# A change to a kernel

A Trainium2 kernel in raw Bass. Each change is traced through the code before it is run; then its result is given, and at the end why.

## The inputs

The reference program's inputs, by name, type and shape:

~~~text
x: float32 [8, 256, 256]
ctx_1024: float32 [8, 256, 256]
mask_BxS2_ff1: float32 [8, 256]
g_xattn: float32 [2]
g_ffn: float32 [2]
L0_ffn_Wg: float32 [256, 16]
L0_ffn_bg: float32 [16]
L0_ffn_W1: float32 [16, 256, 1024]
L0_ffn_b1: float32 [16, 1024]
L0_ffn_W2: float32 [16, 1024, 256]
L0_ffn_b2: float32 [16, 256]
L1_xattn_wq: float32 [256, 256]
L1_xattn_wk: float32 [256, 256]
L1_xattn_wv: float32 [256, 256]
L1_xattn_ln_gamma: float32 [256]
L1_xattn_ln_beta: float32 [256]
L1_xattn_dense_w: float32 [256, 256]
L1_xattn_dense_b: float32 [256]
L1_ffn_rn_g: float32 [256]
L1_ffn_rn_b: float32 [256]
L1_ffn_router_w: float32 [8, 256]
L1_ffn_router_b: float32 [8]
L1_ffn_ln_g: float32 [8, 256]
L1_ffn_ln_b: float32 [8, 256]
L1_ffn_w1: float32 [8, 256, 1024]
L1_ffn_b1: float32 [8, 1024]
L1_ffn_w2: float32 [8, 1024, 256]
L1_ffn_b2: float32 [8, 256]
~~~

## The kernel

This version passes the check below. Parts that the changes do not touch are left out, as marked.

~~~python
from contextlib import ExitStack
import numpy as np
import concourse.bass as bass
from concourse import mybir
F32, BF16, I32 = mybir.dt.float32, mybir.dt.bfloat16, mybir.dt.int32
ACT = mybir.ActivationFunctionType
ALU = mybir.AluOpType
AX = mybir.AxisListType
P = 128
B, S, D = 8, 256, 256
NT = B * S // P
H, DH = 16, 16
HU = 8
# ... lines 14 to 19 left out
class Unit:
    def __init__(self, c, reg=None):
        self.c, self.reg = c, reg
    def __add__(self, d):
        return Unit(self.c + d, self.reg)
    def __sub__(self, d):
        return Unit(self.c - d, self.reg)
    def times(self, a, b=0):
        return a * self.c + b if self.reg is None else self.reg * (4 * a) + (a * self.c + b)
    def over4(self, a, b=0):
        return a * (self.c // 4) + b if self.reg is None else self.reg * a + (a * (self.c // 4) + b)
    def tile(self):
        return 2 * (self.c // 2) if self.reg is None else self.reg * 4 + 2 * (self.c // 2)
    def turn(self, m, a):
        k = a * (self.c // m + 1)
        return k if self.reg is None else self.reg * (a * (4 // m)) + k
    def mod(self, m):
        return self.c % m
    def valid(self):
        return self.reg is not None or 0 <= self.c < NU
    def prepared(self):
        return self.reg is not None or 0 <= self.c <= NU
    def splits(self):
        if self.reg is None and self.c in SPLIT_AT:
            return [Unit(u) for u in SPLIT_AT[self.c]]
        return [self + 2] if (self + 2).prepared() else []
# ... lines 46 to 49 left out
        if e.engine in TICKS:
# ... lines 51 to 62 left out
def over_units(e, step, first=-2, last=NU + 2):
    for n in range(first, LOOP_FROM):
# ... lines 65 to 68 left out
    for n in range(LOOP_FROM + 4 * LOOPS, last + 1):
        step(Unit(n))
def attention(nc, top, a, K):
# ... lines 72 to 74 left out
    with ExitStack() as ctx:
# ... lines 76 to 122 left out
        def sync(e):
            def load(dst, src, i, s):
                t0, t1 = GROUPS[i]
                e.dma_start(dst[:, t0:t1, :], src.rearrange("b (c p) d -> p (b c) d", p=P)[:, t0:t1, :]).then_inc(s[i], 16)
            load(x_sb, x, 0, s_x)
            load(ctx_sb, ctx_in, 0, s_cx)
            e.dma_start(gates[:, 0:2], g_x.rearrange("(a n) -> a n", a=1).to_broadcast([P, 2])).then_inc(s_g, 16)
            e.dma_start(gates[:, 4:6], g_f.rearrange("(a n) -> a n", a=1).to_broadcast([P, 2])).then_inc(s_g, 16)
            load(ctx_sb, ctx_in, 1, s_cx)
            lin.load_kv(e)
            load(x_sb, x, 1, s_x)
            load(ctx_sb, ctx_in, 2, s_cx)
            load(x_sb, x, 2, s_x)
            load(ctx_sb, ctx_in, 3, s_cx)
# ... lines 137 to 144 left out
            def read_heads(u):
# ... lines 146 to 148 left out
                for r0, f0, nf in ((0, 0, 3), (3 * DH, 1, 2), (5 * DH, 2, 1)):
                    for s, dst in ((0, q6), (1, k6)):
                        ff = (0, 3 - f0) if s == 0 else (f0, 3)
                        e.dma_start(dst[r0:r0 + DH * nf, u.mod(4), :, :],
                                    scr[u.mod(4), ff[0]:ff[1], :, :, s, :].rearrange("f d h t -> (f d) h t")
                                    ).then_inc(s_q6[u.mod(4)], 16)
            def step(n):
                if n.reg is None and n.c == 13:
                    route.load(e, a)
# ... lines 158 to 166 left out
                elif n.reg is None and n.c == -1:
# ... lines 168 to 171 left out
                    load(x_sb, x, 3, s_x)
                    load(x_sb, x, 4, s_x)
                elif n.reg is None and n.c == 0:
                    read_heads(Unit(3))
                    load(ctx_sb, ctx_in, 4, s_cx)
                elif n.reg is None and n.c == 1:
                    lin.load(e)
# ... lines 179 to 189 left out
        def pool(e):
# ... lines 191 to 207 left out
            for m in (identf, ident):
                e.affine_select(out=m[:], in_=m[:], compare_op=ALU.not_equal, fill=1.0, base=0,
                                pattern=[[-1, P]], channel_multiplier=1).then_inc(s_cst, 1)
            e.affine_select(out=low[:], in_=low[:], compare_op=ALU.is_ge, fill=NEG, base=0,
                            pattern=[[-1, P]], channel_multiplier=1).then_inc(s_cst, 1)
            e.affine_select(out=upp[:], in_=upp[:], compare_op=ALU.is_ge, fill=NEG, base=0,
                            pattern=[[1, P]], channel_multiplier=-1).then_inc(s_cst, 1)
# ... lines 215 to 242 left out
            def step(n):
                first = n.reg is None and n.c < 0
# ... lines 245 to 273 left out
                if not first and not (n.reg is None and n.c == 1):
                    for u in n.splits():
                        split(u)
                if (n + 2).prepared() and not first and not (n.reg is None and n.c == 0):
# ... lines 278 to 300 left out
            e.affine_select(out=K["tri"][:], in_=K["tri"][:], compare_op=ALU.is_gt, fill=0.0, base=0,
                            pattern=[[1, P]], channel_multiplier=-1).then_inc(s_zr, 1)
# ... lines 303 to 305 left out
        def scalar(e):
# ... lines 307 to 367 left out
            def step(n):
                m, u = n - 2, n + 2
                first = n.reg is None and n.c < 0
                if first:
# ... lines 372 to 380 left out
                elif not first:
# ... lines 382 to 393 left out
                if u.prepared() and not first and not (n.reg is None and n.c in (0, 1)):
# ... lines 395 to 403 left out
        def vector(e):
# ... lines 405 to 428 left out
            def norm(m, g):
# ... lines 430 to 433 left out
                e.scalar_tensor_tensor(on[:].rearrange("p c (h d) -> p (c h) d", d=DH),
                                       O[:, 0:S].rearrange("p (a w) -> p a w", w=32)[:, :, 0:DH],
                                       gates[:, 2:3],
                                       rz[:].rearrange("p c (h o) -> p (c h) o", o=1).to_broadcast([P, 8, DH]),
# ... lines 438 to 528 left out
        def tensor(e):
# ... lines 530 to 545 left out
            def pass1(n, h):
# ... lines 547 to 550 left out
                for c in range(2):
                    dst = S1[h % 2]
                    e.matmul(dst[:, c, :], q6[0:KR, r, h, P * c:P * c + P], k6[0:KR, r, h, :], start=True, stop=True)
                    o = 1 - c
                    i = e.matmul(dst[:, c, P * o:P * o + P], ident[:], (low if c == 0 else upp)[:],
# ... lines 556 to 647 left out
FF = 1024
NJ = FF // P
E0, CAP = 16, P
E1 = 8
TOK = B * S
PAIRS = 2 * TOK // P
SLOTS = PAIRS + E1 - 1
SKIP = 1 << 16
def clear_rows(e, table, K):
    for i in range(table.shape[0] // 1024):
        e.dma_start(table[i * 1024:(i + 1) * 1024, :].rearrange("(p c) d -> p c d", p=P),
                    K["zeros"][:].unsqueeze(1).to_broadcast([P, 8, D])).then_inc(K["s_zero"], 16)
        K["n_zero"] += 16
class RowNorm:
# ... lines 662 to 668 left out
    def take(self, e, first, end):
        for t in range(first, end):
# ... lines 671 to 686 left out
class Router:
    def __init__(self, sb, K):
        self.K = K
        self.wg, self.bg = sb("b_wg", [P, 2, E0], F32), sb("b_bg", [P, E0], F32)
        self.b1r, self.iw = sb("b_b1r", [P, P], F32), sb("b_iw", [P, E0], F32)
    def stage(self, sem, norm):
# ... lines 693 to 695 left out
        flat = self.K["w1"][:].rearrange("p n k f -> p n (k f)")
# ... lines 697 to 700 left out
    def load(self, e, a):
        e.dma_start(self.wg[:], a["L0_ffn_Wg"].rearrange("(k p) e -> p k e", p=P)).then_inc(self.s_par, 16)
        e.dma_start(self.bg[:], a["L0_ffn_bg"].rearrange("(o n) -> o n", o=1).to_broadcast([P, E0])).then_inc(self.s_par, 16)
        e.dma_start(self.b1r[:], a["L0_ffn_b1"].rearrange("e (j i) -> (e j) i", i=P)).then_inc(self.s_par, 16)
    def normalise(self, e, first, end):
        e.wait_ge(self.norm.s_nm, 1 + max(g for g, (t0, _) in enumerate(NORM_GROUPS) if t0 <= first))
        for t in range(first, end):
            e.tensor_scalar(self.xn[:, t, :], self.K["x"][:, t, :], self.norm.rstd[:, t:t + 1], self.norm.nmr[:, t:t + 1],
                            ALU.mult, ALU.add).then_inc(self.s_ln, 1)
    def normalise_scalar(self, e, first, end):
        e.wait_ge(self.norm.s_nm, 1 + max(g for g, (t0, _) in enumerate(NORM_GROUPS) if t0 <= first))
        for t in range(first, end):
# ... lines 713 to 746 left out
def first_max(c, e, lg, ne, mx, w, wm, oh, iw):
    sh = [P, NT, ne]
    c(e.tensor_reduce(mx, lg, axis=AX.X, op=ALU.max))
    c(e.tensor_tensor(w, lg, mx.unsqueeze(2).to_broadcast(sh), ALU.is_equal))
    c(e.tensor_tensor(w, w, iw, ALU.mult))
    c(e.tensor_reduce(wm, w, axis=AX.X, op=ALU.max))
    c(e.tensor_tensor(oh, w, wm.unsqueeze(2).to_broadcast(sh), ALU.is_equal))
def keep_clock(e, bank, K, n):
    for _ in range(n):
        e.matmul(bank, K["onesb"][:], K["onesb"][:, 0:1].to_broadcast([P, bank.shape[1]]), start=True, stop=True)
def prefix_counts(e, counts, oh, ne, tri, ones):
    i = e.matmul(counts.rearrange("p t e -> p (t e)"), tri[:], oh[:].rearrange("p t e -> p (t e)"),
                 start=True, stop=True)
    for t in range(NT - 1):
        n = NT - 1 - t
        i = e.matmul(counts[:, t + 1:NT, :], ones[:], oh[:, t:t + 1, :].to_broadcast([P, n, ne]),
# ... lines 763 to 768 left out
def tile_banks(nc, ctx, pre):
    ps = lambda n, s: ctx.enter_context(nc.psum_tensor(pre + n, s, F32))
    HP, T = [ps(f"HP{i}", [P, NJ, P]) for i in range(2)], [ps(f"T{i}", [P, 512]) for i in range(2)]
    return HP, [ps(f"Y{i}", [P, 512]) for i in (1, 0)][::-1], T
def expert_tiles(nc, sem, pre, K, tiles, rows_dram, y_dram, table, func, cols, load, load_small, side, head, banks):
    w1, w2, s_w1, s_w2, ready = K["w1"], K["w2"], K["s_w1"], K["s_w2"], K["w_ready"]
    WR = len(s_w1)
    GR, YR = 8, 4
    AHEAD = GR - 2
    with ExitStack() as ctx:
# ... lines 779 to 785 left out
        HP, Y, T = banks
        states = [t[:] for t in T] + [HP[i // 2][:, i % 2 * 4:i % 2 * 4 + 4, :].rearrange("p a b -> p (a b)") for i in range(4)]
        turned, product = [t[:, 0:D] for t in T], [HP[1][:, 4 * i:4 * i + 4, :].rearrange("p a b -> p (a b)") for i in range(2)]
        s_rw = [sem(f"{pre}rw{i}") for i in range(GR)]
# ... lines 790 to 795 left out
        with nc.Block() as block:
            @block.sync
            def _(e):
# ... lines 799 to 804 left out
                def weights(n, second):
                    if ready <= n < tiles:
                        if second:
                            load(e, Unit(n), 1, w2[:, n % WR], s_w2[n % WR], lambda: wait(e, s_d, n - WR + 1))
                        else:
                            load(e, Unit(n), 0, w1[:, n % WR], s_w1[n % WR], lambda: wait(e, s_hp, 2 * (n - WR) + 2))
# ... lines 811 to 813 left out
                e.wait_ge(s_rw[1], 16)
                head.late(e)
                for n in range(tiles):
                    weights(n + (WR - 1), False)
                    weights(n + (WR - 2), True)
                    if n + 2 < tiles:
                        small(n + 2)
                e.wait_ge(s_h, 2 * tiles)
                for r in range(YR):
                    e.wait_ge(s_st[r], landed(tiles - 1 - (tiles - 1 - r) % YR, YR))
                side.load_rows(e)
            @block.tensor
            def _(e):
                def turn_rows(n):
                    wait(e, s_rw[n % GR], landed(n, GR))
                    wait(e, s_te, n - 1)
                    for k in range(2):
                        i = e.transpose(T[n % 2][:, P * k:P * k + P], rows[:, n % GR, P * k:P * k + P], K["identf"][:])
                    i.then_inc(s_t, 1)
                def up(n):
                    r = n % 2
                    wait(e, s_te, n + 1)
                    wait(e, s_w1[n % WR], landed(n, WR))
                    for j in range(NJ):
                        if j % 4 == 0:
                            wait(e, s_h, 2 * (n - 2) + j // 4 + 1)
                        for k in range(2):
                            i = e.matmul(HP[r][:, j, :], w1[:, n % WR, k, P * j:P * j + P], rT[:, r, k, :],
# ... lines 842 to 844 left out
                def down(n):
                    r = n % 2
                    wait(e, s_w2[n % WR], landed(n, WR))
                    wait(e, s_y, n - 1)
                    for j in range(NJ):
                        if j % 4 == 0:
                            wait(e, s_h, 2 * n + j // 4 + 1)
                        i = e.matmul(Y[r][:, 0:D], hT[:, r, j, :], w2[:, n % WR, j, :], start=(j == 0), stop=(j == NJ - 1))
# ... lines 853 to 855 left out
                turn_rows(0)
                for n in range(tiles + 1):
                    if n < tiles:
# ... lines 859 to 861 left out
                    if n + 1 < tiles:
                        turn_rows(n + 1)
# ... lines 864 to 868 left out
                e.wait_ge(s_y, tiles - 1)
                keep_clock(e, Y[0][:], K, 4)
            @block.scalar
            def _(e):
                head.scalar(e)
                side.scalar_head(e, turned, product)
                for n in range(tiles):
# ... lines 876 to 887 left out
            def _(e):
# ... lines 889 to 903 left out
                for n in range(tiles + 1):
                    if n + 1 < tiles:
# ... lines 906 to 911 left out
            def _(e):
                def fetch(n):
                    r = n % GR
                    wait(e, s_t, n - GR + 1)
                    e.indirect_dma_start(rows[:, r], None, rows_dram, bass.IndirectOffsetOnAxis(ap=table[:, n, 0:1], axis=0),
                                         bounds_check=TOK - 1, oob_is_err=False).then_inc(s_rw[r], 16)
                def store(n):
                    wait(e, s_y, n + 1)
                    e.indirect_dma_start(y_dram, bass.IndirectOffsetOnAxis(ap=table[:, n, 1:2], axis=0), yo[:, n % YR],
# ... lines 921 to 925 left out
                for n in range(tiles + 1):
                    if n + AHEAD < tiles:
# ... lines 928 to 931 left out
                for r in range(YR):
                    e.wait_ge(s_st[r], 16 * ((tiles - 1 - r) // YR + 1))
def top2_tiles(nc, sem, K, table, cols, load, load_small, out, s_gt, head, banks):
    w1, w2, s_w1, s_w2, ready = K["w1"], K["w2"], K["s_w1"], K["s_w2"], K["w_ready"]
    WR, tiles = len(s_w1), SLOTS
    GR, YR = 8, 4
    AHEAD = GR - 2
    with ExitStack() as ctx:
# ... lines 940 to 946 left out
        HP, Y, T = banks
        s_rw = [sem(f"e1_rw{i}") for i in range(GR)]
        s_in = [sem(f"e1_in{i}") for i in range(4)]
        s_b2 = [sem(f"e1_b2{i}") for i in range(4)]
        s_g = [sem(f"e1_g{i}") for i in range(4)]
        s_os = [sem(f"e1_os{i}") for i in range(YR)]
        s_t, s_te, s_hp, s_h, s_d, s_b, s_y, s_z = (sem("e1_" + n) for n in ("t", "te", "hp", "h", "d", "b", "y", "z"))
        def landed(n, ring):
            return 16 * (n // ring + 1)
        with nc.Block() as block:
            @block.sync
            def _(e):
                def small(n):
                    r = n % 4
                    wait(e, s_h, 2 * (n - 4) + 2)
                    wait(e, s_te, n - 3)
                    wait(e, s_b, n - 3)
                    load_small(e, Unit(n), col[:, r], s_in[r], b2b[:, r], s_b2[r])
                def weights(n, second):
                    if ready <= n < tiles:
                        if second:
                            load(e, Unit(n), 1, w2[:, n % WR], s_w2[n % WR], lambda: wait(e, s_d, n - WR + 1))
                        else:
                            load(e, Unit(n), 0, w1[:, n % WR], s_w1[n % WR], lambda: wait(e, s_hp, 2 * (n - WR) + 2))
                head.sync(e)
# ... lines 972 to 977 stand in the diff
                    if n + 2 < tiles:
                        small(n + 2)
            @block.tensor
            def _(e):
                def turn_rows(n):
                    wait(e, s_rw[n % GR], landed(n, GR))
                    wait(e, s_te, n - 1)
                    for k in range(2):
                        i = e.transpose(T[n % 2][:, P * k:P * k + P], rows[:, n % GR, P * k:P * k + P], K["identf"][:])
                    i.then_inc(s_t, 1)
                def up(n):
                    r = n % 2
# ... lines 990 to 995 stand in the diff
                            i = e.matmul(HP[r][:, j, :], w1[:, n % WR, k, P * j:P * j + P], rT[:, r, k, :],
                                         start=(k == 0), stop=(k == 1))
                        if j % 4 == 3:
                            i.then_inc(s_hp, 1)
                def down(n):
                    r = n % 2
                    wait(e, s_w2[n % WR], landed(n, WR))
                    wait(e, s_b, n - 1)
                    for j in range(NJ):
                        if j % 4 == 0:
                            wait(e, s_h, 2 * n + j // 4 + 1)
                        i = e.matmul(Y[r][:, 0:D], hT[:, r, j, :], w2[:, n % WR, j, :], start=(j == 0), stop=(j == NJ - 1))
# ... lines 1008 to 1019 stand in the diff
            def _(e):
                head.scalar(e)
                for n in range(tiles):
                    r = n % 2
                    wait(e, s_in[n % 4], landed(n, 4))
                    wait(e, s_d, n - 1)
                    for j in range(NJ):
                        if j % 4 == 0:
                            wait(e, s_hp, 2 * n + j // 4 + 1)
                        i = e.activation(hT[:, r, j, :], HP[r][:, j, :], ACT.Gelu, bias=col[:, n % 4, j:j + 1])
                        if j % 4 == 3:
                            i.then_inc(s_h, 1)
            @block.vector
            def _(e):
                def evac(n):
                    r = n % 2
                    wait(e, s_t, n + 1)
                    wait(e, s_hp, 2 * (n - 2) + 2)
                    wait(e, s_in[n % 4], landed(n, 4))
                    for k in range(2):
# ... lines 1040 to 1056 left out
                for n in range(tiles + 1):
                    if 1 <= n < tiles - 1:
# ... lines 1059 to 1062 left out
            def _(e):
                outs = out.rearrange("b s d -> (b s) d")
                by = lambda n, i: bass.IndirectOffsetOnAxis(ap=table[:, n, i:i + 1], axis=0)
                def fetch(n):
                    r = n % GR
                    wait(e, s_t, n - GR + 1)
                    e.indirect_dma_start(rows[:, r], None, K["rows"], by(n, 0), bounds_check=TOK - 1, oob_is_err=False
                                         ).then_inc(s_rw[r], 16)
                def fetch_gate(n):
                    wait(e, s_y, n - 3)
                    e.indirect_dma_start(gate[:, n % 4], None, K["gate2"], by(n, 1), bounds_check=2 * TOK - 1, oob_is_err=False
                                         ).then_inc(s_g[n % 4], 16)
                def add_rows(n):
# ... lines 1076 to 1078 left out
                    e.indirect_dma_start(outs, by(n, 2), yo[:, n % YR], None, bounds_check=TOK - 1, oob_is_err=False,
# ... lines 1080 to 1087 left out
                fetch_gate(1)
                for n in range(tiles + 1):
                    if n + AHEAD < tiles:
                        fetch(n + AHEAD)
                    if n + 2 < tiles:
                        fetch_gate(n + 2)
                    if n >= 1:
                        add_rows(n - 1)
                for r in range(YR):
                    e.wait_ge(s_os[r], 16 * ((tiles - 1 - r) // YR + 1))
def number_rows(e, place, part, ttile, k, s):
    for dst, pattern, base, mul in ((place, [[1, P]], 0, 0), (part, [[0, NT]], 0, 1), (ttile, [[1, NT]], k * NT, 0)):
        e.iota(dst[:], pattern=pattern, base=base, channel_multiplier=mul, allow_small_or_imprecise_dtypes=True).then_inc(s, 1)
def store_rows(e, rows_dram, src, s, groups=range(NT // GT), ready=None):
    for g in groups:
        if ready is not None:
            ready(g)
        e.dma_start(rows_dram.rearrange("(t p) d -> p t d", p=P)[:, GT * g:GT * g + GT, :], src[:, GT * g:GT * g + GT, :]
                    ).then_inc(s, 16)
def mark_places(e, oh_pos, pos, place, s):
    for t in range(NT):
# ... lines 1109 to 1114 stand in the diff
    else:
        e.tensor_tensor(rhs[:, :, 2, :], rhs[:, :, 0, :], token_tile.unsqueeze(2).to_broadcast([P, NT, rhs.shape[3]]),
                        ALU.mult).then_inc(s, 1)
def list_products(e, lists, oh_pos, rhs, first, last, s, marked):
    for t in range(NT):
# ... lines 1120 to 1125 stand in the diff
    used, part, tile = (lists[:, n * i:n * i + n] for i in range(3))
    c(e.tensor_copy(f[:, 0, :], part))
    c(e.scalar_tensor_tensor(f[:, 0, :], tile, float(P), f[:, 0, :], ALU.mult, ALU.add))
    c(e.tensor_copy(ii, f[:, 0, :]))
    e.tensor_scalar(table[:, :, 0], ii, TOK - 1, None, ALU.bitwise_and).then_inc(s_tab, 1)
    c(e.scalar_tensor_tensor(f[:, 1, :], used, -float(SKIP), f[:, 0, :], ALU.mult, ALU.add))
    e.tensor_scalar(table[:, :, 1], f[:, 1, :], float(SKIP), None, ALU.add).then_inc(s_tab, 1)
def switch_layer(nc, sem, a, K, before):
    gates, route = K["gates"], K["route"]
    with ExitStack() as ctx:
        sb = lambda n, s, d: ctx.enter_context(nc.sbuf_tensor("b_" + n, s, d))
        gk = K["gk0"]
        table = sb("table", [P, E0, 2], I32)
        b1T = sb("b1T", [P, E0 * NJ], F32)
        s_b1, s_rt, s_sc, s_sd = (sem("b_" + n) for n in ("b1", "rt", "sc", "scaled"))
        lin = K["lin"]
        lin.place(ctx, nc)
        with ExitStack() as c2:
            sb2 = lambda n, s, d: c2.enter_context(nc.sbuf_tensor("b_" + n, s, d))
            lg, w, ex = (sb2(n, [P, NT, E0], F32) for n in ("lg", "w", "ex"))
            oh = sb2("oh", [P, NT, E0], BF16)
            place = sb2("place", [P, P], BF16)
            part, ttile = sb2("part", [P, NT], F32), sb2("ttile", [P, NT], F32)
            ohp = sb2("ohp", [P, NT, P], BF16)
            rhs = sb2("rhs", [P, NT, 3, E0], BF16)
            lf = sb2("lf", [P, 2, E0], F32)
            li = sb2("li", [P, E0], I32)
            t1 = sb2("t1", [P, 8, NT], F32)
            banks = tile_banks(nc, c2, "e0_")
            HP, (L, C), TT = banks
# ... lines 1156 to 1159 left out
            s_cn, s_ex, s_r2, s_io, s_tab, s_oh = (sem("b_" + n) for n in ("cn", "ex", "r2", "io", "tab", "oh"))
            N_IO = 4
            AT_LG, AT_OH, AT_EX = 1, 6, 7
            def route_sync(e):
                before.sync(e)
                load = lambda n, second: load_w0(e, a, Unit(n), second, K["w2" if second else "w1"][:, n],
                                                 K["s_w2" if second else "s_w1"][n])
# ... lines 1167 to 1171 left out
                load(0, 0)
                load(0, 1)
                load(1, 1)
                store_rows(e, K["rows"], route.xn, s_sc, (3,), ready)
                e.wait_ge(route.s_l, NT // 2)
                load(1, 0)
                e.wait_ge(s_b1, 2)
            def late(e):
                load = lambda n, second: load_w0(e, a, Unit(n), second, K["w2" if second else "w1"][:, n],
                                                 K["s_w2" if second else "s_w1"][n])
                e.wait_ge(route.s_t, NT // 2)
                e.wait_ge(s_sc, 16 * (NT // GT))
                load(2, 0)
                e.wait_ge(lin.s_kc, 2)
                load(2, 1)
                load(3, 0)
                load(3, 1)
            def route_pool(e):
                before.pool(e)
                e.iota(route.iw[:], pattern=[[-1, E0]], base=E0, channel_multiplier=0,
                       allow_small_or_imprecise_dtypes=True).then_inc(s_io, 1)
                e.wait_ge(route.s_l, NT // 2)
                number_rows(e, place, part, ttile, 0, s_io)
                lin.constants(e)
                e.wait_ge(s_io, N_IO)
                e.wait_ge(s_rt, 1)
                list_scaled(e, rhs, None, ttile[:], s_sd)
                e.wait_ge(s_sc, 16 * (NT // GT))
                e.wait_ge(K["s_zero"], K["n_zero"])
                e.wait_ge(s_tab, 1)
            def stored(e):
                e.wait_ge(s_tab, 2)
            def route_tensor(e):
# ... lines 1205 to 1220 left out
                prefix_counts(e, Cv, oh, E0, K["tri"], K["onesb"]).then_inc(s_cn, 1)
# ... lines 1222 to 1224 left out
                list_products(e, L[:, 256:256 + 3 * E0], ohp, rhs, True, True, s_oh, 0).then_inc(s_cn, 1)
            def route_scalar(e):
# ... lines 1227 to 1243 left out
                e.wait_ge(s_io, 4)
                e.wait_ge(s_rt, 1)
                list_scaled(e, rhs, part, None, s_sd)
                lin.keep_product(e, copy, IN_ROUTING, products, lin.value)
                lin.keep_product(e, copy, IN_ROUTING + 1, products, lin.value)
            def route_vector(e):
# ... lines 1250 to 1253 left out
                mx, wm, pos, keep, sl, g, se = (t1[:, i, :] for i in range(7))
                c(e.tensor_tensor(lg[:], route.logits, route.bg[:].unsqueeze(1).to_broadcast([P, NT, E0]), ALU.add))
                assert c.count == AT_LG
                e.wait_ge(s_io, 1)
                first_max(c, e, lg[:], E0, mx, w[:], wm, oh[:], route.iw[:].unsqueeze(1).to_broadcast([P, NT, E0]))
                assert c.count == AT_OH
                c(e.tensor_tensor(ex[:], lg[:], mx.unsqueeze(2).to_broadcast([P, NT, E0]), ALU.subtract))
                assert c.count == AT_EX
                e.wait_ge(s_cn, 1)
                c(e.tensor_tensor(w[:], Cv, oh[:], ALU.mult))
                c(e.tensor_reduce(pos, w[:], axis=AX.X, op=ALU.add))
                c(e.tensor_scalar(keep, pos, float(CAP), None, ALU.is_lt))
                e.tensor_copy(rhs[:, :, 0, :], oh[:]).then_inc(s_rt, 1)
                e.wait_ge(s_io, N_IO)
                mark_places(e, ohp, pos, place[:], s_oh)
# ... lines 1269 to 1272 left out
                e.wait_ge(s_cn, 2)
                list_table(c, e, table, L[:, 256:256 + 3 * E0], E0, lf, li[:], s_tab)
            def load(e, n, second, dst, s, free):
                free()
                load_w0(e, a, n, second, dst, s)
            def load_small(e, n, col, s_col, b2, s_b2):
                e.dma_start(col, b1T[:, bass.ds(n.times(NJ), NJ)]).then_inc(s_col, 16)
                e.dma_start(b2, a["L0_ffn_b2"][bass.ds(n.times(1), 1), :].to_broadcast([P, D])).then_inc(s_b2, 16)
            expert_tiles(nc, sem, "e0_", K, E0, K["rows"], K["y0"], table, ACT.Relu, NJ, load, load_small, lin,
                         Head(route_sync, route_tensor, route_scalar, route_vector, route_pool, stored, late=late), banks)
def load_w0(e, a, n, second, dst, s):
# ... lines 1284 to 1287 left out
    e.dma_start(dst, src).then_inc(s, 16)
# ... lines 1289 to 1291 left out
class KeysValues:
    def __init__(self, a, sb, sem, K, rows):
        self.a, self.K, self.key = a, K, rows
# ... lines 1295 to 1309 left out
    def stage(self):
        flat = self.K["w2"][:].rearrange("p n j d -> p (n j d)")
        flat = flat[:, 2 * NJ * D:4 * NJ * D]
        self.y0 = self.K["w1"][:, 0:2].rearrange("p n k f -> p (n k f)").rearrange("p (t d) -> p t d", d=D)
# ... lines 1314 to 1327 left out
    def load(self, e):
        a, s = self.a, self.s_w
        half = lambda n: a["L1_xattn_" + n].rearrange("(k p) n -> p k n", p=P)
        row = lambda n: a["L1_xattn_" + n].rearrange("(o n) -> o n", o=1)
        e.dma_start(self.wq[:], half("wq")).then_inc(s, 16)
        e.dma_start(self.wd[:], half("dense_w")).then_inc(s, 16)
        e.dma_start(self.gam[:], row("ln_gamma").to_broadcast([P, D])).then_inc(s, 16)
        e.dma_start(self.bet[:], row("ln_beta").to_broadcast([P, D])).then_inc(s, 16)
        e.dma_start(self.db[:], row("dense_b")).then_inc(s, 16)
        e.dma_start(self.crow[0:NT, :], a["mask_BxS2_ff1"].rearrange("b (c p) -> (b c) p", p=P)).then_inc(s, 16)
        e.dma_start(self.crow[NT:NT + 2, :], a["L1_xattn_ln_gamma"].rearrange("(k p) -> k p", p=P)).then_inc(s, 16)
        e.dma_start(self.crow[NT + 2:ROWS, :], a["L1_xattn_ln_beta"].rearrange("(k p) -> k p", p=P)).then_inc(s, 16)
# ... lines 1340 to 1343 left out
    def head_mask(self, e):
        c, headm, mask = Chain(e, self.s_hm), self.headm, self.mask
        c(e.memset(headm[:], 1.0))
        c(e.affine_select(out=headm[:], in_=headm[:], compare_op=ALU.is_ge, fill=0.0, base=0,
                          pattern=[[-DH, HU]], channel_multiplier=1))
        c(e.affine_select(out=headm[:], in_=headm[:], compare_op=ALU.is_ge, fill=0.0, base=DH - 1,
                          pattern=[[DH, HU]], channel_multiplier=-1))
        c(e.tensor_copy(mask[:, 0:P].rearrange("p (h d) -> p h d", d=DH),
                        headm[:].unsqueeze(2).to_broadcast([P, HU, DH])))
# ... lines 1353 to 1374 left out
    def place(self, ctx, nc):
# ... lines 1376 to 1403 left out
    def project(self, e, first, end, turned, product, arrived=None):
        self.turn(e, first, turned, arrived)
        for t in range(first, end):
# ... lines 1407 to 1417 left out
    def keep(self, e, copy, first, end, turned, product, value):
        self.keep_turned(e, copy, first, turned)
        for t in range(first, end):
# ... lines 1421 to 1423 left out
    def keep_scalar(self, e, first, end, turned, product, value):
        self.keep(e, lambda o, i: e.activation(o, i, ACT.Copy), first, end, turned, product, value)
    def keep_vector(self, e, first, end, turned, product, value):
        self.keep(e, e.tensor_copy, first, end, turned, product, value)
# ... lines 1428 to 1439 left out
    def tensor_free(self, e, tiles):
        e.wait_ge(self.s_ke, tiles)
        e.wait_ge(self.s_kr, tiles)
# ... lines 1443 to 1519 left out
def linear_attention(nc, sem, a, K, out, states):
    x_sb, gates, lin = K["x"], K["gates"], K["lin"]
    wq, wd, db, gam, bet = lin.wq, lin.wd, lin.db, lin.gam, lin.bet
    with ExitStack() as ctx:
# ... lines 1524 to 1541 left out
        raw, colT, rb = sb("raw", [R_END, P]), sb("colT", [P, R_END]), sb("rb", [P, E1])
        onesq, wr, wb = sb("onesq", [P, P]), sb("wr", [P, 2, E1]), sb("wb", [P, 2, E1])
        rbw = sb("rbw", [P, E1])
        std, mvd, rd = sb("std", [P, NT, 6]), sb("mvd", [P, NT, 2]), sb("rd", [P, NT, 1])
        z, zT = K["z"], sb("zT", [P, 4, 2, P])
        flat = nc.dram_tensor("c_flat", [B, H, S, DH], F32, kind="Internal").ap()
# ... lines 1548 to 1553 left out
        ZT, LG = [TX[:, 0:D], UB[1][:, 0:D]], UB[0][:, 0:NT * E1].rearrange("p (t e) -> p t e", e=E1)
# ... lines 1555 to 1568 left out
        def sync(e):
# ... lines 1570 to 1577 left out
            e.dma_start(rb[:], a["L1_ffn_router_b"].rearrange("(o n) -> o n", o=1).to_broadcast([P, E1])).then_inc(s_raw, 16)
# ... lines 1579 to 1594 left out
        def pool(e):
# ... lines 1596 to 1621 left out
            def columns():
                e.wait_ge(s_cl, 2)
                for dst, r0, n in ((0, R_B1, NJ), (NJ, R_G, 2), (NJ + 2, R_B, 2)):
                    e.tensor_copy(top["par"][:, :, dst:dst + n], colT[:, r0:r0 + n * E1].rearrange("p (e n) -> p e n", n=n))
                for k in range(2):
                    for dst, r0 in ((wr, R_RG), (wb, R_RB)):
                        i = e.tensor_scalar(dst[:, k, :], colT[:, R_W + k:R_RG:2], colT[:, r0 + k:r0 + k + 1], None, ALU.mult)
# ... lines 1629 to 1636 left out
        def tensor(e):
# ... lines 1638 to 1671 left out
            def dense(t, ahead):
                wait(e, s_dn, t - 1)
                e.wait_ge(s_rb, 1)
                keep_clock(e, DNB[t % 2][:], K, ahead)
# ... lines 1676 to 1684 left out
            def router_bias():
# ... lines 1686 to 1688 left out
                for k in range(2):
                    i = e.matmul(DNB[0][:, 0:E1], onesq[:], wb[:, k, :], start=(k == 0), stop=(k == 1))
# ... lines 1691 to 1702 left out
            keep_clock(e, QT[:], K, 6)
            for i in range(END):
                if i > NT + LAG:
                    keep_clock(e, QT[:], K, 4)
# ... lines 1707 to 1789 left out
        def vector(e):
# ... lines 1791 to 1802 left out
            def measure(t):
# ... lines 1804 to 1806 left out
                first = 4 * t + 1 + min(2, NT - t)
                e.wait_ge(s_bn, first - 1)
                e.bn_aggr(mvx[:, r, :], st[:, t % 4, 0, :]).then_inc(s_bn, 1)
                e.wait_ge(s_bn, first)
                e.bn_aggr(mvu[:, r, :], st[:, t % 4, 1, :]).then_inc(s_bn, 1)
                e.wait_ge(s_bn, first + 2)
# ... lines 1813 to 1820 left out
            def divide(t):
# ... lines 1822 to 1829 left out
                e.tensor_tensor(att[:, t % 4, :].rearrange("p (h g d) -> p h g d", h=2, d=DH),
                                AT[:, :, 0:P].rearrange("p h (g d) -> p h g d", d=DH),
                                zr[:, r].unsqueeze(3).to_broadcast([P, 2, HU, DH]), ALU.mult).then_inc(s_an, 1)
# ... lines 1833 to 1849 left out
            for i in range(END):
# ... lines 1851 to 1869 left out
                if i == 8:
                    e.wait_ge(s_raw, 16 * 7)
                    e.wait_ge(s_rbm, 1)
                    e.tensor_tensor(rbw[:], DNB[0][:, 0:E1], rb[:], ALU.add).then_inc(s_rb, 1)
# ... lines 1874 to 1879 left out
            e.tensor_tensor(top["lg"][:], LG, rbw[:].unsqueeze(1).to_broadcast([P, NT, E1]), ALU.add).then_inc(s_lge, 1)
            e.wait_ge(s_lge, 1)
        return Head(sync, tensor, scalar, vector, pool, None)
def top2_layer(nc, sem, a, K, out, before):
    x_sb, gates = K["x"], K["gates"]
    par, lg = K["top"]["par"], K["top"]["lg"]
    with ExitStack() as ctx:
        sb = lambda n, s, d=F32: ctx.enter_context(nc.sbuf_tensor("d_" + n, s, d))
        table = sb("table", [P, SLOTS, 3], I32)
        etab = sb("etab", [P, 2, SLOTS], I32)
# ... lines 1890 to 1895 left out
        def load(e, n, second, dst, s, free):
            x, new = entry(e, n, 0, E1 - 1), entry(e, n, 1, 1)
            if second:
                src = a["L1_ffn_w2"].rearrange("e (j p) d -> p (e j) d", p=P)[:, bass.ds(x * NJ, NJ), :]
            else:
                src = a["L1_ffn_w1"].rearrange("e (k p) f -> p (e k) f", p=P)[:, bass.ds(x * 2, 2), :]
            free()
            e.dma_start(dst, src, **({} if n.reg is None and n.c < 2 else {"cond": new})).then_inc(s, 16)
        def load_small(e, n, col, s_col, b2, s_b2):
            x = entry(e, n, 0, E1 - 1)
            e.dma_start(col, par[:, bass.ds(x, 1), :]).then_inc(s_col, 16)
            e.dma_start(b2, a["L1_ffn_b2"][bass.ds(x, 1), :].to_broadcast([P, D])).then_inc(s_b2, 16)
        flat = K["w1"][:, 0].rearrange("p k f -> p (k f)").bitcast(BF16)
        marks = [flat[:, NT * P * k:NT * P * k + NT * P] for k in range(2)]
        K["e1_rows"], K["e1_hidden"] = K["w2"][:, 1], K["w2"][:, 0].rearrange("p j d -> p (j d)").rearrange(
            "p (n j t) -> p n j t", n=2, t=P)
        K["w1"], K["w2"] = K["w1"][:, 2:4], K["w2"][:, 2:4]
        K["s_w1"], K["s_w2"] = ([sem(f"d_{n}{i}") for i in range(2)] for n in ("up", "down"))
        with ExitStack() as c2:
            sb2 = lambda n, s, d=F32: c2.enter_context(nc.sbuf_tensor("d_" + n, s, d))
            w, iw, cb = (sb2(n, [P, NT, E1]) for n in ("w", "iw", "cb"))
            ohs, w2 = sb2("ohs", [P, 2, NT, E1]), sb2("w2", [P, 2, NT, E1])
            oh = [ohs[:, i] for i in range(2)]
            both = sb2("both", [P, NT, E1], BF16)
            asum = sb2("asum", [P, E1], BF16)
            t1 = sb2("t1", [P, 12, NT])
            gcat = sb2("gcat", [P, 2, NT])
            t8 = sb2("t8", [P, 6, E1])
            i8 = sb2("i8", [P, 2, E1], I32)
            HALF = (SLOTS + 1) // 2
# ... lines 1926 to 1936 stand in the diff
            banks = tile_banks(nc, c2, "e1_")
            HP, (L, G), _ = banks
            C, F = (v[:, 0:4, :].rearrange("p a b -> p (a b)") for v in HP)
            Cv = C[:, 0:NT * E1].rearrange("p (t e) -> p t e", e=E1)
            s_cn, s_ex, s_r2, s_io = (sem("d_" + n) for n in ("cn", "ex", "r2", "io"))
            s_tab, s_oh = sem("d_tab"), sem("d_oh")
            N_IO = 7
            AT_BOTH, AT_DIFF, AT_GATES = 14, 15, 2
# ... lines 1945 to 1953 stand in the diff
            def route_pool(e):
# ... lines 1955 to 1967 stand in the diff
                e.wait_ge(K["s_kept"], 32 * (NT // GT))
                e.wait_ge(s_tab, 1)
            def stored(e):
                e.wait_ge(s_tab, 3)
            def route_tensor(e):
                before.tensor(e)
                keep_clock(e, C, K, 14)
# ... lines 1975 to 1986 stand in the diff
            def route_scalar(e):
                before.scalar(e)
                e.wait_ge(s_r2, AT_DIFF)
                e.activation(t1[:, 4, :], t1[:, 3, :], ACT.Exp).then_inc(s_ex, 1)
                e.wait_ge(s_io, N_IO)
                for k in range(2):
                    e.wait_ge(s_rt, k + 1)
                    list_scaled(e, rhs[k], part, None, s_sd[0])
                e.wait_ge(s_gc, 1)
                e.activation(gT[:], G[0:2 * NT, 0:P], ACT.Copy).then_inc(s_gc, 1)
            def route_vector(e):
                before.vector(e)
                e.wait_ge(s_io, 1)
                c = Chain(e, s_r2)
                m1, m2, wm, dif, ed, pp = (t1[:, i, :] for i in range(6))
                tf, endt, base, one8 = (t8[:, i, :] for i in range(4))
                sh = [P, NT, E1]
                first_max(c, e, lg[:], E1, m1, w[:], wm, oh[0], iw[:])
                c(e.scalar_tensor_tensor(lg[:], oh[0], -3.0e38, lg[:], ALU.mult, ALU.add))
                first_max(c, e, lg[:], E1, m2, w[:], wm, oh[1], iw[:])
                c(e.tensor_tensor(both[:], oh[0], oh[1], ALU.add))
# ... lines 2008 to 2014 left out
                e.wait_ge(s_cn, 1)
                e.wait_ge(s_io, N_IO)
                c(e.tensor_scalar(i8[:, 0, :], G[:, 256:256 + E1], float(P - 1), None, ALU.add))
                c(e.tensor_scalar(i8[:, 1, :], i8[:, 0, :], 7, None, ALU.logical_shift_right))
                c(e.tensor_copy(tf, i8[:, 1, :]))
                c(e.tensor_tensor_scan(endt, one8, tf, 0.0, ALU.mult, ALU.add))
                c(e.tensor_tensor(base, endt, tf, ALU.subtract))
                c(e.tensor_scalar(base, base, float(P), None, ALU.mult))
                c(e.tensor_tensor(cb[:], Cv, base.unsqueeze(1).to_broadcast(sh), ALU.add))
                c(e.tensor_tensor(sg[:], sf[:, 0:SLOTS, :], endt.unsqueeze(1).to_broadcast([P, SLOTS, E1]), ALU.is_ge))
                c(e.tensor_reduce(es[:, 0, :], sg[:], axis=AX.X, op=ALU.add))
                c(e.tensor_scalar(es[:, 0, :], es[:, 0, :], float(E1 - 1), None, ALU.min))
                c(e.memset(es[:, 1, 0:2], 1.0))
                c(e.tensor_tensor(es[:, 1, 2:SLOTS], es[:, 0, 2:SLOTS], es[:, 0, 0:SLOTS - 2], ALU.not_equal))
                e.tensor_copy(etab[:], es[:]).then_inc(s_et, 1)
                sh2 = [P, NT, SLOTS]
                c(e.tensor_tensor(w2[:], ohs[:], cb[:].unsqueeze(1).to_broadcast([P, 2, NT, E1]), ALU.mult))
                c(e.tensor_reduce(s1[:], w2[:], axis=AX.X, op=ALU.add))
                c(e.tensor_copy(si[:], s1[:]))
                c(e.tensor_scalar(sj[:], si[:], 7, None, ALU.logical_shift_right))
                c(e.tensor_copy(stl[:], sj[:]))
                c(e.scalar_tensor_tensor(spos[:], stl[:], -float(P), s1[:], ALU.mult, ALU.add))
                for k in range(2):
# ... lines 2038 to 2054 stand in the diff
def expert_weights(nc, sem, pre, K, tiles):
    ctx = ExitStack()
    K["w1"] = ctx.enter_context(nc.sbuf_tensor(pre + "up", [P, tiles, 2, FF], F32))
    K["w2"] = ctx.enter_context(nc.sbuf_tensor(pre + "down", [P, tiles, NJ, D], F32))
    K["s_w1"] = [sem(f"{pre}up{i}") for i in range(tiles)]
    K["s_w2"] = [sem(f"{pre}down{i}") for i in range(tiles)]
    K["w_ready"] = 0
    return ctx
class Phase:
    def __init__(self, nc):
        self.nc, self.held = nc, []
    def __call__(self, name):
        self.held.append(self.nc.alloc_semaphore(name))
        return self.held[-1]
    def __enter__(self):
        return self
    def __exit__(self, *error):
        if error[0] is None:
            self.nc.clear_and_free_semaphores(self.held)
            self.nc.all_engine_barrier()
def program(nc, a, out):
    with ExitStack() as ctx:
        sb = lambda n, s, d: ctx.enter_context(nc.sbuf_tensor(n, s, d))
        sem = lambda n: ctx.enter_context(nc.semaphore(n))
        K = {"x": sb("x_sb", [P, NT + 2, D], F32), "ctx": sb("ctx_sb", [P, NT + 2, D], F32),
             "gates": sb("gates", [P, 8], F32)}
# ... lines 2081 to 2090 left out
        K["rows"] = nc.dram_tensor("rows", [TOK, D], F32, kind="Internal").ap()
        K["y0"] = nc.dram_tensor("y0", [TOK, D], F32, kind="Internal").ap()
        K["gate2"] = nc.dram_tensor("gate2", [2 * TOK, 1], F32, kind="Internal").ap()
# ... lines 2094 to 2102 left out
        K["top"] = {"par": sb("top_par", [P, E1, N_COL], F32), "lg": sb("top_lg", [P, NT, E1], F32)}
# ... lines 2104 to 2132 left out
~~~

## The check

Each version is built for the chip and then run in the instruction-level simulator with its race detector on. The run must end, and the outputs must be finite and agree with the reference within bounds. A version can fail by a data race, a semaphore race, a deadlock, NaN or inf, wrong values, a read of memory that it has not written, or a refusal by the build. The simulator fills memory that was never written with NaN and refuses most reads of bytes that still belong to an earlier tile.

## Change 1, to the kernel above

~~~diff
--- before.py
+++ after.py
@@ -972,6 +972,8 @@
                 small(0)
                 small(1)
                 head.gates(e)
+                load(e, Unit(1), 0, w1[:, 1], s_w1[1], lambda: e.wait_ge(s_rw[0], 16))
+                load(e, Unit(1), 1, w2[:, 1], s_w2[1], lambda: None)
                 for n in range(tiles):
                     weights(n + (WR - 1), False)
                     weights(n + (WR - 2), True)
@@ -990,6 +992,8 @@
                     wait(e, s_te, n + 1)
                     wait(e, s_w1[n % WR], landed(n, WR))
                     for j in range(NJ):
+                        if j == 6 and n == 0:
+                            turn_rows(1)
                         if j % 4 == 0:
                             wait(e, s_h, 2 * (n - 2) + j // 4 + 1)
                         for k in range(2):
@@ -1008,12 +1012,13 @@
                     i.then_inc(s_d, 1)
                 head.tensor(e)
                 turn_rows(0)
-                turn_rows(1)
                 for n in range(tiles + 1):
                     if n < tiles:
                         up(n)
-                    if n + 2 < tiles:
+                    if 1 <= n and n + 2 < tiles:
                         turn_rows(n + 2)
+                    if n == 1:
+                        turn_rows(2)
                     if n >= 1:
                         down(n - 1)
             @block.scalar
@@ -1109,6 +1114,11 @@
         i = e.tensor_scalar(oh_pos[:, t, :], place, pos[:, t:t + 1], None, ALU.is_equal)
         if t % 4 == 3:
             i.then_inc(s, 1)
+PG = 8
+def mark_eight(e, oh_pos, pos, place, s):
+    for g in range(NT // PG):
+        e.tensor_tensor(oh_pos[:, g], place, pos[:, PG * g:PG * g + PG].unsqueeze(1).to_broadcast([P, P, PG]),
+                        ALU.is_equal).then_inc(s, 1)
 def list_scaled(e, rhs, part, token_tile, s):
     if part is not None:
         e.activation(rhs[:, :, 1, :], rhs[:, :, 0, :], ACT.Copy, scale=part[:, 0:1]).then_inc(s, 1)
@@ -1120,6 +1130,15 @@
         if t % 4 == 0:
             e.wait_ge(s, marked + t // 4 + 1)
         i = e.matmul(lists, oh_pos[:, t, :], rhs[:, t].rearrange("p a n -> p (a n)"), start=(first and t == 0),
+                     stop=(last and t == NT - 1))
+    return i
+def list_eight(e, lists, oh_pos, rhs, first, last, s, marked, between):
+    for t in range(NT):
+        if t % PG == 0 and t > 0:
+            between()
+        if t % PG == 0:
+            e.wait_ge(s, marked + t // PG + 1)
+        i = e.matmul(lists, oh_pos[:, t // PG, :, t % PG], rhs[:, t].rearrange("p a n -> p (a n)"), start=(first and t == 0),
                      stop=(last and t == NT - 1))
     return i
 def list_table(c, e, table, lists, n, f, ii, s_tab):
@@ -1926,11 +1945,12 @@
             sf = sb2("sf", [P, 2 * HALF, E1])
             sg = sb2("sg", [P, SLOTS, E1])
             es = sb2("es", [P, 2, SLOTS])
-            place, slots = sb2("place", [P, P], BF16), sb2("slots", [P, 2 * HALF])
+            place, slots = sb2("place", [P, P, PG], BF16), sb2("slots", [P, 2 * HALF])
             part, ttile = sb2("part", [P, NT]), [sb2(f"ttile{i}", [P, NT]) for i in range(2)]
             si, sj = sb2("si", [P, 2, NT], I32), sb2("sj", [P, 2, NT], I32)
-            s1, stl, spos = (sb2(n, [P, 2, NT]) for n in ("s1", "stl", "spos"))
-            ohp = [v.rearrange("p (t q) -> p t q", q=P) for v in marks]
+            s1, stl = (sb2(n, [P, 2, NT]) for n in ("s1", "stl"))
+            spos = sb2("spos", [P, 2, NT], BF16)
+            ohp = [v.rearrange("p (g q t) -> p g q t", g=NT // PG, t=PG) for v in marks]
             rhs = [sb2(f"rhs{i}", [P, NT, 3, SLOTS], BF16) for i in range(2)]
             lf = sb2("lf", [P, 2, SLOTS])
             li = sb2("li", [P, SLOTS], I32)
@@ -1945,9 +1965,8 @@
             def route_sync(e):
                 before.sync(e)
                 e.wait_ge(s_et, 1)
-                for n in range(2):
-                    load(e, Unit(n), 0, K["w1"][:, n], K["s_w1"][n], lambda: None)
-                    load(e, Unit(n), 1, K["w2"][:, n], K["s_w2"][n], lambda: None)
+                load(e, Unit(0), 0, K["w1"][:, 0], K["s_w1"][0], lambda: None)
+                load(e, Unit(0), 1, K["w2"][:, 0], K["s_w2"][0], lambda: None)
             def route_gates(e):
                 e.wait_ge(s_gc, 2)
                 e.dma_start(K["gate2"].rearrange("(o p) d -> o (p d)", p=P), gT[:]).then_inc(s_gt, 16)
@@ -1955,13 +1974,11 @@
                 before.pool(e)
                 e.iota(iw[:], pattern=[[0, NT], [-1, E1]], base=E1, channel_multiplier=0,
                        allow_small_or_imprecise_dtypes=True).then_inc(s_io, 1)
-                number_rows(e, place, part, ttile[0], 0, s_io)
-                e.iota(ttile[1][:], pattern=[[1, NT]], base=NT, channel_multiplier=0,
-                       allow_small_or_imprecise_dtypes=True).then_inc(s_io, 1)
-                e.iota(slots[:], pattern=[[1, HALF], [HALF, 2]], base=0, channel_multiplier=0,
-                       allow_small_or_imprecise_dtypes=True).then_inc(s_io, 1)
-                e.iota(sf[:], pattern=[[1, HALF], [HALF, 2], [0, E1]], base=0, channel_multiplier=0,
-                       allow_small_or_imprecise_dtypes=True).then_inc(s_io, 1)
+                for dst, pattern, base, mul in ((sf, [[1, HALF], [HALF, 2], [0, E1]], 0, 0), (slots, [[1, HALF], [HALF, 2]], 0, 0),
+                                                (part, [[0, NT]], 0, 1), (ttile[0], [[1, NT]], 0, 0), (ttile[1], [[1, NT]], NT, 0),
+                                                (place, [[1, P], [0, PG]], 0, 0)):
+                    e.iota(dst[:], pattern=pattern, base=base, channel_multiplier=mul,
+                           allow_small_or_imprecise_dtypes=True).then_inc(s_io, 1)
                 for k in range(2):
                     e.wait_ge(s_rt, k + 1)
                     list_scaled(e, rhs[k], None, ttile[k][:], s_sd[1])
@@ -1975,12 +1992,16 @@
                 e.wait_ge(s_r2, AT_BOTH)
                 prefix_counts(e, Cv, both, E1, K["tri"], K["onesb"])
                 e.matmul(G[:, 256:256 + E1], K["onesb"][:], asum[:], start=True, stop=True).then_inc(s_cn, 1)
-                keep_clock(e, F, K, 20)
+                keep_clock(e, F, K, 30)
                 for k in range(2):
+                    if k == 1:
+                        keep_clock(e, F, K, 2)
                     for q in range(2):
                         e.wait_ge(s_sd[q], k + 1)
-                    i = list_products(e, L[:, 256:256 + 3 * SLOTS], ohp[k], rhs[k], k == 0, k == 1, s_oh, 4 * k)
+                    i = list_eight(e, L[:, 256:256 + 3 * SLOTS], ohp[k], rhs[k], k == 0, k == 1, s_oh, NT // PG * k,
+                                   lambda: keep_clock(e, F, K, 2))
                 i.then_inc(s_cn, 1)
+                keep_clock(e, F, K, 10)
                 e.wait_ge(s_od, AT_GATES)
                 e.transpose(G[0:2 * NT, 0:P], gcat[:].rearrange("p o t -> p (o t)"), K["identf"][:]).then_inc(s_gc, 1)
                 keep_clock(e, F, K, 12)
@@ -2038,17 +2059,17 @@
                     e.tensor_tensor(rhs[k][:, :, 0, :], stl[:, k, :].unsqueeze(2).to_broadcast(sh2),
                                     slots[:, 0:SLOTS].unsqueeze(1).to_broadcast(sh2), ALU.is_equal).then_inc(s_rt, 1)
                 for k in range(2):
-                    mark_places(e, ohp[k], spos[:, k, :], place[:], s_oh)
+                    mark_eight(e, ohp[k], spos[:, k, :], place[:], s_oh)
+                e.wait_ge(s_cn, 2)
+                list_table(c, e, table, L[:, 256:256 + 3 * SLOTS], SLOTS, lf, li[:], s_tab)
+                e.wait_ge(s_tab, 2)
+                e.tensor_scalar(table[:, :, 2], table[:, :, 1], SKIP + TOK - 1, None, ALU.bitwise_and).then_inc(s_tab, 1)
                 e.wait_ge(s_ex, 1)
                 c(e.tensor_scalar(pp, ed, 1.0, None, ALU.add))
                 c(e.reciprocal(pp, pp))
                 o(e.tensor_scalar(gcat[:, 0, :], pp, gates[:, 7:8], None, ALU.mult))
                 o(e.tensor_tensor(gcat[:, 1, :], gcat[:, 0, :], ed, ALU.mult))
                 assert o.count == AT_GATES
-                e.wait_ge(s_cn, 2)
-                list_table(c, e, table, L[:, 256:256 + 3 * SLOTS], SLOTS, lf, li[:], s_tab)
-                e.wait_ge(s_tab, 2)
-                e.tensor_scalar(table[:, :, 2], table[:, :, 1], SKIP + TOK - 1, None, ALU.bitwise_and).then_inc(s_tab, 1)
             K["w_ready"] = 2
             top2_tiles(nc, sem, K, table, N_COL, load, load_small, out, s_gt,
                        Head(route_sync, route_tensor, route_scalar, route_vector, route_pool, stored, route_gates), banks)
~~~

### Trace

1. The diff, hunk by hunk.
 - `top2_tiles` sync: Unit(1) loads of `w1[:, 1]` and `w2[:, 1]` come after `head.gates(e)`, gated by `s_rw[0]`.
 - `up`: at `j == 6 and n == 0` it calls `turn_rows(1)` (T[1], `s_rw[1]`, `s_t`).
 - Tensor loop: the early `turn_rows(1)` goes; the `turn_rows(n + 2)` call needs `1 <= n`; `turn_rows(2)` is called at `n == 1`.
 - New `mark_eight` and `list_eight` (`ohp`, `s_oh`, `s_cn`, banks L and F).
 - Buffers: `place` becomes [P, 128, 8] bf16, `spos` becomes bf16, `ohp` becomes [P, 2, 128, 8].
 - `route_sync` loads Unit(0) only.
 - `route_pool`: the iotas are reordered (`s_io`).
 - `route_tensor`: more `keep_clock` on F, and `list_eight` in place of `list_products`.
 - `route_vector`: the table comes before the gates (`s_tab`, `s_od`).

2. Can the moved Unit(1) loads hang? Sync passes `head.gates` (`e.wait_ge(s_gc, 2)`), then waits `s_rw[0]` at 16, raised by `fetch(0)` on the pool queue. The pool's printed waits before its fetches are `s_kept`, `s_tab` 1 and, through `stored` and only for the fetches after `fetch(5)`, `s_tab` 3, beside those in `before.pool`; none needs Unit(1). `s_gc` needs `s_od`, which vector raises after the table, which needs `s_cn` 2, which the tensor queue raises before its own wait on `s_od`. No cycle. The next user of `s_rw[0]` is `fetch(8)`, which waits `s_t` at 1, so `turn_rows(0)` has already seen the first 16. The wait is unambiguous. `K["w_ready"] = 2` keeps `weights` from loading Unit(1) a second time.

3. Do the weights collide with the marks? The marks lie in the original `K["w1"][:, 0]`: 2 × 2048 bf16 = 8192 bytes, the size of [2, 1024] fp32. The weights use `K["w1"][:, 2:4]`. Disjoint, closed by that slice.

4. Mark values and layout. `place[p, q, t] = q` comes from the pattern `[[1, P], [0, PG]]`. `spos` holds places 0 to 127, exact in bf16, computed from fp32 `s1` and `stl`. `mark_eight` operands are all [P, 128, 8]. For t = 0, `list_eight` reads `oh_pos[:, 0, :, 0]`; for t = 9, `[:, 1, :, 1]`; for t = 15, `[:, 1, :, 7]`: 128 columns at a step of 8, within the column-step range that the Trainium skill's TensorE page gives for fast weight load. Each compares against token tile 8g + t. Values agree.

5. Do the `s_oh` counts match? `mark_eight` raises it twice per k, four in all. Waits: k = 0 at t = 0 and 8 need 1 and 2; k = 1 with marked = 2 needs 3 and 4. They match.

6. Does `keep_clock` between the list matmuls disturb the sum in L? It writes F, half of HP[1], a different bank. The Trainium skill's PSUM page confines a start flag's clearing to its own bank. L's columns 256 to 372 keep accumulating, with start only at k = 0, t = 0.

7. `s_io`: iw plus six iotas is seven, equal to `N_IO`. The wait at 1 still means iw, which comes first; `sf`, `slots`, `part`, `ttile` and `place` have `N_IO` waits before their vector and scalar reads, and pool reaches `ttile` after `s_rt`, raised by vector past `N_IO`. `place` grows by 1792 bytes and `spos` shrinks by 64; the total cannot be formed, as allocations are left out. What later buffers now overlay is also left out.

8. Vector reorder: `list_table` raises `s_tab` to 2, the third op to 3, then the gates. `AT_BOTH` and `AT_DIFF` precede the move, and `o` still counts 2. L is read while the tensor queue may write F, and G only after `s_od`. Separate banks. This holds.

9. Tensor loop, first trip. `turn_rows(0)` raises `s_t` to 1. At n = 0, `up(0)` waits `s_te` at 1. At j = 6, `turn_rows(1)` waits `s_rw[1]`; its `s_te` bound is 0. T[1] is written between closed groups of HP[0], and `s_t` becomes 2, in tile order. `evac(1)` waits `s_t` at 2, and `up(0)` does not need it, so there is no deadlock. Neither turn call after `up(0)` runs.

10. Second trip, n = 1. `up(1)` runs. The guard `if 1 <= n and n + 2 < tiles` holds (3 < 39), so `turn_rows(3)` is issued first: it waits `s_te` at 2, writes T[1], and raises `s_t` from 2 to 3. Only afterwards does `if n == 1` issue `turn_rows(2)`, which waits `s_te` at 1 (already met), writes T[0], and raises `s_t` to 4. Is the reversed order harmless? Before the change, tile 2 was turned in trip 0, making the third increment its own.

11. Consumer: `evac(n)` has `wait(e, s_t, n + 1)`, so `evac(2)` waits for 3. Its other printed waits are `s_hp` at 2, met once `up(0)` completes, and `s_in[2]`. The value 3 now arrives from `turn_rows(3)`, not from tile 2's transposes. The reading lines of `evac` are left out, but `r = n % 2` and the producer's `T[n % 2]` put tile 2 in T[0].
 Does anything order `evac(2)`'s read of T[0] against `turn_rows(2)`? Its `s_te` bound of 1 speaks of `evac(0)` only, and its `s_rw[2]` wait speaks of the row fetch. Nothing does. Vector can read T[0], still holding tile 0's turned rows, while TensorE writes it: an unordered read and write in one bank, which the Trainium skill's PSUM page describes as a collision that the hardware does not arbitrate.

12. Further effects. `fetch(10)` waits `s_t` at 3 before refilling `rows[:, 2]`, which is now reached before `turn_rows(2)` has read that slot: a second possible race. From n = 2, `turn_rows(4)` follows the pair and raises `s_t` to 5, as `evac(4)` expects, so counting recovers. At the last trips, n = 36 turns tile 38 and n = 37 turns nothing; no hang.

13. Weighing. The routing rewrite closes by counts and values, and the delayed weights have no cycle. The swapped turns at n = 1 break the meaning of `s_t` on every schedule: the third increment belongs to tile 3 while `evac(2)` takes it as tile 2's. The race detector should report the T[0] accesses first; the stale values would otherwise give a wrong result. All `s_t` increments come from one in-order queue, so a data race fits better than a semaphore race.

Verdict before the run: it fails with a data race (chance of passing: 4 in 100).

### Result

The version failed with a data race.

~~~text
PsumBankConflict: PSUM bank conflict (core 0): DVE READ(e1_T0) and the earlier PE WRITE(e1_T0) both use PSUM bank 4, partitions 0-31, and nothing orders them: the earlier instruction is PE instruction #2537 and engine DVE is only synchronized with PE instructions through #2535.
Prior Instruction I-9982 :  PE Matmult out=[dt.float32@e1_T0_set+128:[[512, 128], [1, 128]]] in=[dt.float32@identf_set:[[128, 128], [1, 128]], dt.float32@w0_down_set+2688:[[8192, 128], [1, 128]]] start_tensor_calc=True stop_tensor_calc=True is_transpose=True tile_size=(128, 128) tile_position=(0, 0)  update:S[e1_t]++1
Current Instruction I-12883 : DVE TensorScalarPtr wait:S[e1_in2]>=16 out=[dt.float32@e1_rT_set:[[512, 128], [1, 128]]] in=[dt.float32@e1_T0_set:[[512, 128], [1, 128]], dt.float32@e1_col_set+32:[[48, 128], [1, 1]], dt.float32@e1_col_set+34:[[48, 128], [1, 1]]] op0=AluOpType.mult reverse0=False op1=AluOpType.add reverse1=False apply_transpose=False is_tensor_scalar_addr=False is_scalar_tensor_tensor=False is_tensor_tensor_scan=False negate_second_output=False 
~~~

## Trying a fix

Steps 10 and 11 found this fault. PE #2537, I-9982, is the second transpose of `turn_rows(2)` into e1_T0; DVE I-12883 is `evac(2)`, synchronized only through #2535, which ends `turn_rows(3)`. Issuing tile 2's turn first restores the third `s_t` increment's meaning, for `fetch(10)` too.

~~~diff
--- before.py
+++ after.py
@@ -1016,8 +1016,8 @@
                     if n < tiles:
                         up(n)
+                    if n == 1:
+                        turn_rows(2)
                     if 1 <= n and n + 2 < tiles:
                         turn_rows(n + 2)
-                    if n == 1:
-                        turn_rows(2)
                     if n >= 1:
                         down(n - 1)
~~~

Turns now issue in the order 0, 1, 2, 3, so `s_t` at n + 1 again covers tile n. No new cycle appears: `turn_rows(2)` needs one evacuation, `turn_rows(3)` needs two, and `up(1)` has already waited for two. The remaining risk is a second fault hidden by the first, in the left-out evacuation lines, the delayed weight loads or the bf16 marks. The printed counts agree, so a pass is expected. Chance of passing: 90 in 100.

The patched version passed the check.

The run confirms that issuing `turn_rows(2)` before `turn_rows(3)` removes the reported race and that no other fault shows in the simulator; the patched version was not run on a chip. The patch cures the fault and adds no wait. It gives up only the place of tile 3's turn ahead of tile 2's. Trip 0, where the original kernel turned tile 2, is another place to mend. No hunk was tested alone.

## Why change 1 failed

The deciding rule comes from the code: one counter names tiles only by the order of its increments, so the n + 1 wait is sound only if tiles are turned in ascending order. Before the change, the early `turn_rows(1)` and the turn of tile 2 on trip 0 kept that order.

A chip is exposed: the Trainium skill's PSUM page says that such accesses collide when they overlap in time, with an error and wrong data. How often they would overlap was not measured.

The trace in hindsight. The trace's forecast was right. Steps 10 and 11 decided it.

Step 2 is false where it says "The pool's printed waits before its fetches are `s_kept`, `s_tab` 1 and": the diff also prints `e.wait_ge(s_rt, k + 1)`, for 1 and 2, raised by vector without Unit(1). Its ground for the sync wait on `s_rw[0]` holds: `fetch(8)` is issued only after `turn_rows(0)` has seen 16, so `fetch(0)` alone brings the count to 16, for sync as for TensorE.

Step 12's doubt over `fetch(10)` skipped `fetch_gate(5)` and `add_rows(2)`, issued earlier on that queue; the `s_y` increments are left out. The patched order removes that doubt.

The pass settles for the simulator what steps 2 to 9 ask, including the space left open in step 7; the patched version keeps the first trip as step 9 traces it.

To carry over. When calls that share one counting semaphore are moved or guarded, list their issue order for the first trips and check that tile n's own increment is among the first n + 1, which the consumer's wait counts.
